# A change to a kernel

A Trainium2 kernel in raw Bass. Each change is traced through the code before it is run; then its result is given, and at the end why.

## The inputs

From the reference program:

~~~python
kernel_name = 'mk_early_fusion_d2_tok_img256_r4_ecc6dc'
~~~

The reference program's inputs, by name, type and shape:

~~~text
x: float32 [8, 1, 1024, 64]
txt: float32 [8, 32, 64]
L0_tok_d_gamma_batched: float32 [1024, 1024]
L0_tok_Wq: float32 [64, 64]
L0_tok_bq: float32 [64]
L0_tok_Wk: float32 [64, 64]
L0_tok_bk: float32 [64]
L0_tok_Wv: float32 [64, 64]
L0_tok_bv: float32 [64]
L0_tok_Wo: float32 [64, 64]
L0_tok_bo: float32 [64]
L0_tok_prelu_a: float32 []
L0_attn_qkv_w: float32 [64, 192]
L0_attn_qkv_b: float32 [192]
L0_attn_proj_w: float32 [64, 64]
L0_attn_proj_b: float32 [64]
L0_attn_rpb_table: float32 [127, 8]
L0_ffn_gate_w: float32 [64, 16]
L0_ffn_gate_b: float32 [16]
L0_ffn_w1: float32 [16, 64, 128]
L0_ffn_b1: float32 [16, 128]
L0_ffn_w2: float32 [16, 128, 64]
L0_ffn_b2: float32 [16, 64]
L0_ffn_gamma: float32 [64]
L0_ffn_beta: float32 [64]
L1_attn_Wq: float32 [64, 64]
L1_attn_Wkv: float32 [128, 64]
L1_attn_Wproj: float32 [64, 64]
L1_attn_bproj: float32 [64]
L1_ffn_ln1_w: float32 [64]
L1_ffn_ln2_w: float32 [64]
L1_ffn_wq: float32 [64, 64]
L1_ffn_wk: float32 [32, 64]
L1_ffn_wv: float32 [32, 64]
L1_ffn_wo: float32 [64, 64]
L1_ffn_router_w: float32 [8, 64]
L1_ffn_w1: float32 [8, 170, 64]
L1_ffn_w2: float32 [8, 64, 170]
L1_ffn_w3: float32 [8, 170, 64]
~~~

## The kernel

This version passes the check below. Parts that the changes do not touch are left out, as marked.

~~~python
from contextlib import ExitStack
import numpy as np
import concourse.bass as bass
from concourse import mybir
F32 = mybir.dt.float32
BF16 = mybir.dt.bfloat16
U32 = mybir.dt.uint32
ALU = mybir.AluOpType
ACT = mybir.ActivationFunctionType
AX = mybir.AxisListType
P = 128
B = 8
TX = 1024
TT = 32
N = TX + TT
C = 64
NT = 9
FULL = 8
NPAD = NT * P
# ... lines 20 to 24 left out
class Names:
    def __init__(self, nc, ctx, const, stage):
        self.nc, self.ctx, self.const, self.stage = nc, ctx, const, stage
        self.side = ("left", "right")[const["building"] % 2]
    def sb(self, name, shape, dt=F32):
        return self.ctx.enter_context(self.nc.sbuf_tensor(f"{self.stage}_{name}", shape, dt, side=self.side))
    def sems(self, *names):
        held, made = self.const["held"][self.const["building"]]
        new = [held.enter_context(self.nc.semaphore(f"{self.stage}_{n}")) for n in names]
        made.extend(new)
        return new
    def pool_dma(self, const, n):
        return [const["ctx"].enter_context(self.nc.semaphore(f"{self.stage}_pool_dma{i}")) for i in range(n)]
def enter(eng, const, who):
    no, done = const["no"], const["done"]
# ... lines 40 to 54 left out
    no = const["no"]
# ... lines 56 to 60 left out
    numbers = sorted(sem.num for sem in const["held"][no - 2][1])
# ... lines 62 to 71 left out
    no = const["no"]
    fetch = const["fetch"].pop(no + 1, None)
# ... lines 74 to 83 left out
    fetch = const["fetch"].pop(const["no"], None)
    if fetch is not None:
        fetch(sp)
def rows(t):
    return P if t < FULL else TT
def apart(eng, const):
    eng.sem_inc(const["passed"], 1)
def build_constants(nc, const):
    with ExitStack() as ctx:
        zeroed, made = (const["ctx"].enter_context(nc.semaphore(n)) for n in ("cst_zeroed", "cst_made"))
# ... lines 94 to 103 left out
def at_least(eng, sem, value):
    if not isinstance(value, int) or value > 0:
        eng.wait_ge(sem, value)
def by_two(eng, step):
    step(0, 0, True, False)
    for it in range(0, (B - 2) // 2):
        for u in range(2):
            step(it * 2 + (1 + u), (1 + u) % 2, False, False)
    step(B - 1, (B - 1) % 2, False, True)
def two_ahead(eng, step):
    for it in range(0, (B - 2) // 2):
# ... lines 115 to 118 left out
def arrived(eng, sems, b, par, n=1):
    eng.wait_ge(sems[par], (b // 2 + 1) * 16 * n if isinstance(b, int) else (b - par) * 8 * n + 16 * n)
def token_mix(nc, a, const, ps, h_out):
# ... lines 122 to 125 left out
    ACC, SIDE = (2, 3), (5, 6, 7)
    QK_BANK, V_BANK = (7, 5, 6, 7), 5
    with ExitStack() as ctx:
        nm = Names(nc, ctx, const, "mix")
# ... lines 130 to 134 left out
        wf = nm.sb("wf", [P, V0 + C])
        wr = nm.sb("wr", [P, V0 + C])
        wA = nm.sb("wA", [P, V0 + C], BF16)
        wB = nm.sb("wB", [P, V0 + C], BF16)
        wC = nm.sb("wC", [P, V0 + C], BF16)
# ... lines 140 to 145 left out
        xs = nm.sb("xs", [P, nt, 4, C], BF16)
        x1 = nm.sb("x1", [P, TX], BF16)
        x2 = nm.sb("x2", [P, TX], BF16)
# ... lines 149 to 161 left out
        res = nm.sb("res", [P, nt, C])
# ... lines 163 to 166 left out
        S = dict(zip(names, nm.sems(*names)))
# ... lines 168 to 172 left out
        def beside(b, par, first, last, n, end_parts, front_parts):
# ... lines 174 to 176 left out
            for at, part in front_parts:
# ... lines 178 to 183 stand in the diff
            enter(sp, const, "sp")
            sp.dma_start(wvT[:, :], a["L0_tok_WvT2"]).then_inc(S["w_in"], 16)
            sp.dma_start(wo[:, :], a["L0_tok_Wo"]).then_inc(S["w_in"], 16)
            sp.dma_start(bvb[:, :], a["L0_tok_bv_cols"]).then_inc(S["w_in"], 16)
            for r in range(2):
                half = slice(r * C, (r + 1) * C)
                sp.dma_start(wf[half, 0:V0], a["L0_tok_wqqkk"]).then_inc(S["w_in"], 16)
# ... lines 191 to 194 left out
            def load(b, par):
                sp.dma_start(x[:, par, :, :], a["x"][bass.ds(b, 1), 0].rearrange("b (t p) c -> p (b t) c", p=P))\
                    .then_inc(x_in[par], 16)
# ... lines 198 to 202 left out
            def store(b):
                sp.wait_ge(S["res_made"], b + 1)
                sp.dma_start(h_img[bass.ds(b, 1), 0:TX, :].rearrange("b (t p) c -> p (b t) c", p=P), res[:, :, :])\
                    .then_inc(S["stored"], 16)
# ... lines 207 to 223 left out
            def front(b, par):
                pool.wait_ge(S["hi_made"], b + 1)
                pool.tensor_tensor(xrest[:, :, :], x[:, par, :, :], xs[:, :, 0, :], ALU.subtract).then_inc(S["rest_made"], 1)
                pool.wait_ge(S["mid_made"], b + 1)
                pool.tensor_tensor(xs[:, :, 2, :], xrest[:, :, :], xs[:, :, 1, :], ALU.subtract).then_inc(S["low_made"], 1)
# ... lines 229 to 293 left out
            def step(b, par, first, last):
                for n in range(NS):
                    scores(b, par, n + 2, last)
                    if n % 2:
                        weigh(b, par, n // 2)
                    beside(b, par, first, last, n, end_parts, front_parts)
# ... lines 300 to 336 left out
                def mid(i):
                    act.wait_ge(S["qrest_made"], b * 4 + i + 1)
                    dst = mid2[:, i, :] if i < 2 else kB[:, par, (i % 2) * BANK:(i % 2 + 1) * BANK]
                    act.activation(dst, rest2[:, i, :], ACT.Identity).then_inc(S["qmid_made"], 1)
# ... lines 341 to 381 left out
        def _(dve):
            enter(dve, const, "dve")
            def rest(i):
                def part(b, par):
                    dve.wait_ge(S["qhi_made"], b * 4 + i + 1)
                    src = hi2[:, i, :] if i < 2 else kA[:, par, (i % 2) * BANK:(i % 2 + 1) * BANK]
                    dve.scalar_tensor_tensor(rest2[:, i, :], ps[:, QK_BANK[i], :], bqk[:, i // 2:i // 2 + 1], src, ALU.add,
                                             ALU.subtract).then_inc(S["qrest_made"], 1)
                return part
# ... lines 391 to 418 left out
            def step(b, par, first, last):
                for n in range(NS):
                    dve.wait_ge(S["s_mm"], b * NS + n + 1)
                    at_least(dve, S["pv_mm"], b * nt + n // 2 - 1)
                    dve.tensor_tensor(g[:, n % 4, :], ps[:, n % 2, :], gamT[:, n // 2, (n % 2) * BANK:(n % 2 + 1) * BANK],
                                      ALU.mult).then_inc(S["g_made"], 1)
                    beside(b, par, first, last, n, end_parts, front_parts)
# ... lines 426 to 428 left out
            dve.tensor_tensor(wr[:, :], wf[:, :], wA[:, :], ALU.subtract).then_inc(S["wr_made"], 1)
            dve.wait_ge(S["wb_made"], 1)
            dve.tensor_tensor(wC[C:P, :], wr[C:P, :], wB[C:P, :], ALU.subtract).then_inc(S["wc_made"], 1)
# ... lines 432 to 436 left out
                    .then_inc(S["gt_cp"], 1)
# ... lines 438 to 447 stand in the diff
    dve.tensor_scalar(var[:, 0:n], stats[:, 0:n, 1], LN_EPS, None, ALU.add).then_inc(var_made, 1)
    dve.wait_ge(root_made, k + 1)
    dve.reciprocal(rstd[:, 0:n], sq[:, 0:n]).then_inc(rstd_made, 1)
def heads_prep(nc, a, const, ps, h_in, qt_d, kt_d, qs_d, v_d, vt_d):
    H, D = 8, 8
    R = 64
    with ExitStack() as ctx:
        nm = Names(nc, ctx, const, "pre")
# ... lines 456 to 462 left out
        xT = nm.sb("xT", [C + 1, NPAD])
# ... lines 464 to 466 left out
        rest = nm.sb("rest", [P, 5, 2, 2 * C])
# ... lines 468 to 481 left out
        v_out = nm.sems("v_out0", "v_out1")
# ... lines 483 to 487 left out
        def parts(x, m, slot0, n, step=1):
# ... lines 489 to 500 stand in the diff
            first_loads(sp, const)
            sp.wait_ge(zeroed, 6)
            def load(b, par):
                arrived_rows(sp, b)
                src = h_b[bass.ds(b, 1), :, :]
                sp.dma_start(h[:, par, 0:FULL, :], src[:, 0:TX, :].rearrange("b (t p) c -> p (b t) c", p=P)).then_inc(h_in_s[par], 16)
                for r in (0, TT):
                    sp.dma_start(h[r:r + TT, par, FULL, :], src[:, TX:N, :].rearrange("b n c -> (b n) c")).then_inc(h_in_s[par], 16)
# ... lines 509 to 657 left out
        def _(dve):
# ... lines 659 to 695 left out
            def low(b, m):
                n = tiles(m)
                for s, (x, got, slot, has) in enumerate(((qs, 5, 5, 3), (ks, 0, 0, 2))):
                    dve.wait_ge((qmid_made, kmid_made)[s], b * NB + m + 1)
                    dve.tensor_tensor(parts(x, m, slot, 1)[:, :, 0, :],
                                      rest[:, m, s, 0:n * C].rearrange("p (a d) -> p a d", d=D),
                                      parts(x, m, has, 1)[:, :, 0, :], ALU.subtract).then_inc(low_made, 1)
            def step(b, par, first, last):
# ... lines 704 to 724 left out
                dve.wait_ge(k_out, b * 16)
                for s, x in enumerate((qT, kT)):
                    dve.tensor_copy(x[:, :, TX:N], ps[:, 2, :].bitcast(BF16)[:, s * 4 * TT:(s + 1) * 4 * TT]
# ... lines 728 to 737 stand in the diff
    stage = "cau"
    U = 4
    PPB = kt_d.shape[1]
# ... lines 741 to 743 left out
    D = 16
    DV = D + 1
    RING, MRING, QT = 4, 3, 3
# ... lines 747 to 768 left out
    with ExitStack() as ctx:
        nm = Names(nc, ctx, const, stage)
# ... lines 771 to 786 left out
        stored = nm.pool_dma(const, 2)
# ... lines 788 to 793 left out
        def ms_rows(col):
            return ms[:, :, :].rearrange("p t (s r) -> p t s r", r=P)[:, :, :, col]
        def body(eng, step):
# ... lines 797 to 804 stand in the diff
            def load(it, u):
                bi, pp = pair_of(it, u)
                if pp == 0:
                    arrived_heads(sp, (it * U + u) // PPB)
                for dst, src in ((qT[:, u, :, :], qt_d[bi, pp].rearrange("b w p n -> p (b w) n")),
# ... lines 810 to 812 left out
                    sp.dma_start(dst, src).then_inc(loads[u], 16)
            for u in range(U):
                load(0, u)
            for it in range(1, IT):
# ... lines 817 to 822 stand in the diff
            pool.memset(mask_kq[:, :], 0.0).then_inc(set_up, 1)
# ... lines 824 to 1004 left out
        def _(dve):
# ... lines 1006 to 1010 left out
            def make(k, u):
# ... lines 1012 to 1030 left out
                dve.tensor_tensor(ms_rows(RM + 2), mrest[:, :, :], ms_rows(RM + 1), ALU.subtract).then_inc(c_made, 1)
            def step(it, last):
                for u in range(U - 1 if last else U):
# ... lines 1034 to 1042 stand in the diff
    U, PPB = 4, 4
    pairs = B * PPB
    IT = pairs // U
    D = 8
    DV = D + 1
    QT, MRING, PRING = 2, 3, 4
# ... lines 1049 to 1063 left out
    with ExitStack() as ctx:
        nm = Names(nc, ctx, const, stage)
# ... lines 1066 to 1086 left out
        stored = nm.pool_dma(const, 2)
        loads = nm.sems("load0", "load1", "load2", "load3")
# ... lines 1089 to 1092 left out
        def body(eng, step):
# ... lines 1094 to 1104 stand in the diff
            first_loads(sp, const)
            def load(it, u):
                if u == 0:
                    arrived_heads(sp, it)
                bi = bass.ds(it, 1)
# ... lines 1110 to 1120 left out
            for u in range(U):
                load(0, u)
            for it in range(1, IT):
# ... lines 1124 to 1129 stand in the diff
# ... lines 1130 to 1311 left out
        def _(dve):
# ... lines 1313 to 1326 left out
            def make(k, u):
# ... lines 1328 to 1352 left out
                dve.tensor_tensor(ms_rows(2), mrest[:, :, :], ms_rows(1), ALU.subtract).then_inc(c_made, 1)
            def step(it, last):
                for u in range(U - 1 if last else U):
# ... lines 1356 to 1610 stand in the diff
MK = B * N // MN
EN = MN // 2
def moe(nc, a, const, ps, stage, relu, E, h_in, outer, h_out, gate_w, gate_b, norm_w, w1_d, b1_d, w3_d, w2_d, b2_d,
# ... lines 1614 to 1616 left out
    NW = 1 if relu else 2
    WC = NW * hidden
# ... lines 1619 to 1630 left out
    with ExitStack() as ctx:
        nm = Names(nc, ctx, const, stage)
        wf = nm.sb("wf", [P, WC])
# ... lines 1634 to 1652 left out
        x1 = nm.sb("x1", [P, 2, EN])
# ... lines 1654 to 1681 left out
        res = nm.sb("res", [P, MT, C])
# ... lines 1683 to 1688 left out
        S = dict(zip(names, nm.sems(*names)))
        h_sem = nm.sems("h_in0", "h_in1")
        block = const["block"]
        WB, SIDE, ACC = 4, 6, 7
# ... lines 1693 to 1708 left out
        def rows_of(d, k, s):
            return d[bass.ds(k * MN + s * EN, EN), :].rearrange("(t p) c -> p t c", p=P)
        def tiles_of(t, s):
            return t.rearrange("p (t s) c -> p s t c", s=2)[:, s, :, :]
# ... lines 1713 to 1718 stand in the diff
                if not relu:
                    sp.dma_start(wf[r:r + C, hidden:2 * hidden], w3_d).then_inc(S["w_in"], 16)
            if relu:
                sp.dma_start(gbias[:, :], gate_b.rearrange("(o c) -> o c", o=1).broadcast_to([P, E])).then_inc(S["vec_in"], 16)
                for i, n in enumerate(("L0_ffn_gamma", "L0_ffn_beta")):
                    sp.dma_start(gb[:, i, :], a[n].rearrange("(o c) -> o c", o=1).broadcast_to([P, C])).then_inc(S["vec_in"], 16)
# ... lines 1725 to 1731 stand in the diff
            first_loads(sp, const)
            def load(k, par):
                arrived_rows(sp, ((k + 1) * MN - 1) // N)
                for s in range(2):
                    sp.dma_start(tiles_of(h[:, par, :, :], s), rows_of(h_in, k, s)).then_inc(h_sem[par], 16)
# ... lines 1737 to 1757 left out
            def store(k):
                sp.wait_ge(S["res_made"], k + 1)
                for s in range(2):
                    sp.dma_start(rows_of(h_out, k, s), tiles_of(res[:, :, :], s)).then_inc(S["stored"], 16)
# ... lines 1762 to 1811 left out
            def step(k, par, first, last):
                for n in range(NH):
                    beside(k, par, first, last, n, end_parts, route_parts)
# ... lines 1815 to 1966 left out
        def _(dve):
# ... lines 1968 to 2129 left out
            if relu:
                dve.wait_ge(S["rows_in"], NROWS)
                for x in range(3):
# ... lines 2133 to 2136 left out
                    if x < 2:
                        dve.tensor_tensor(b2[:, (x + 1) % 2, :, :], b2[:, x % 2, :, :], b2s[:, x, :, :], ALU.subtract)\
                            .then_inc(S["b2_rest"], 1)
# ... lines 2140 to 2147 stand in the diff
    UN = 3 * EP
    HID = UN * P
    MT, EN = 8, BANK
# ... lines 2151 to 2165 left out
    with ExitStack() as ctx:
        nm = Names(nc, ctx, const, stage)
# ... lines 2168 to 2182 left out
        x1 = nm.sb("x1", [P, 2, EN])
# ... lines 2184 to 2205 left out
        res = nm.sb("res", [P, MT, C])
# ... lines 2207 to 2210 left out
        S = dict(zip(names, nm.sems(*names)))
# ... lines 2212 to 2230 left out
        def column(n):
# ... lines 2232 to 2244 stand in the diff
            first_loads(sp, const)
            def load(j, par):
                arrived_rows(sp, (j * 2 * EN + 2 * en(j) - 1) // N)
                for s in range(2):
                    sp.dma_start(tiles_of(h[:, par, :, :], j, s), rows_of(h_in, j, s)).then_inc(h_sem[par], 16)
# ... lines 2250 to 2261 left out
            def store(j):
                sp.wait_ge(S["side_read"], use_no["y_turn", j] + 1)
                for s in range(2):
                    sp.dma_start(rows_of(h_out, j, s), tiles_of(res[:, :, :], j, s)).then_inc(S["stored"], 16)
# ... lines 2266 to 2442 left out
                dve.tensor_reduce(ssum[:, 0:mt(j)], sqr[:, 0:mt(j), :], AX.X, ALU.add).then_inc(S["sum_made"], 1)
# ... lines 2444 to 2531 left out
def linear_attn(nc, a, const, ps, h_in, o_d):
    H, D = 8, 8
    DV = D + 1
    with ExitStack() as ctx:
        nm = Names(nc, ctx, const, "lin")
# ... lines 2537 to 2543 left out
        xT = nm.sb("xT", [C, N])
# ... lines 2545 to 2559 left out
        S = dict(zip(names, nm.sems(*names)))
        S.update(zip(("stored",), nm.pool_dma(const, 1)))
        h_sem = nm.sems("h_in0", "h_in1")
# ... lines 2563 to 2574 stand in the diff
            first_loads(sp, const)
            sp.wait_ge(S["zeroed"], 1)
            def load(b, par):
                arrived_rows(sp, b)
# ... lines 2579 to 2591 stand in the diff
            pool.memset(h[:, :, FULL, :], 0.0).then_inc(S["zeroed"], 1)
            pool.memset(va[:, :, C:C + 1], 1.0).then_inc(S["ones_set"], 1)
            tidy(pool, const)
            for b in range(0, B):
                pool.wait_ge(S["o_cp"], b * 3 + 3)
                pool.dma_start(o_d[bass.ds(b, 1), 0].rearrange("b r n -> (b r) n"), o[:, :]).then_inc(S["stored"], 16)
# ... lines 2598 to 2676 left out
        def _(dve):
# ... lines 2678 to 2729 left out
                    .then_inc(S["cb_made"], 1)
# ... lines 2731 to 2738 stand in the diff
    HR = HQ + HK
    with ExitStack() as ctx:
        nm = Names(nc, ctx, const, "cpr")
# ... lines 2742 to 2753 left out
        xT = nm.sb("xT", [C, NPAD])
# ... lines 2755 to 2773 left out
        S = dict(zip(names, nm.sems(*names)))
        S["v_out"], *u_out = nm.pool_dma(const, 3)
        h_sem = nm.sems("h_in0", "h_in1")
        qk_out = nm.sems("qk_out0", "qk_out1")
# ... lines 2778 to 2780 left out
        TILES = [(0, 4), (4, 8), (8, 9)]
        XT, QKV, TURN = 0, 2, 5
# ... lines 2783 to 2786 left out
        def copied(n):
            b, c = divmod(n, NTURN)
            e = TURNS[c][2]
            return S[f"{e}_cp"], b * len(by_engine[e]) + by_engine[e].index(c) + 1
# ... lines 2791 to 2802 stand in the diff
            first_loads(sp, const)
            sp.wait_ge(S["zeroed"], 5)
            def load(b, par):
                arrived_rows(sp, b)
                bi = bass.ds(b, 1)
                sp.dma_start(h[:, par, 0:FULL, :], h_b[bi, 0:TX, :].rearrange("b (t p) c -> p (b t) c", p=P)).then_inc(h_sem[par], 16)
                for r in (0, TT):
                    sp.dma_start(h[r:r + TT, par, FULL, :], h_b[bi, TX:N, :].rearrange("b n c -> (b n) c")).then_inc(h_sem[par], 16)
            def step(b, par, more):
                bi = bass.ds(b, 1)
# ... lines 2813 to 2965 left out
        def _(dve):
# ... lines 2967 to 3061 left out
            measure(1, 1)
# ... lines 3063 to 3072 stand in the diff
    f = np.outer(np.arange(n, dtype=np.float32), inv)
# ... lines 3074 to 3090 left out
    rest = np.zeros((rows_, experts_, C), np.float32)
# ... lines 3092 to 3126 left out
def program(nc, a, out):
    with ExitStack() as ctx:
        ps = ctx.enter_context(nc.psum_tensor("ps", [P, 8, BANK], F32))
        const = {
            "eye": ctx.enter_context(nc.sbuf_tensor("eye", [P, P], F32)),
            "eye16": ctx.enter_context(nc.sbuf_tensor("eye16", [P, P], BF16)),
            "ctx": ctx,
# ... lines 3134 to 3140 stand in the diff
        hid = [dram(f"hidden_{i}", [B * N, C]) for i in range(5)]
# ... lines 3142 to 3146 left out
        o_d = dram("o_d", [B, 2, 8 * 9, N])
# ... lines 3148 to 3155 left out
        stages = (
            token_mix(nc, a, const, ps, hid[0]),
            heads_prep(nc, a, const, ps, hid[0], qt_d, kt_d, qs_d, v_d, vt_d),
            attend_heads(nc, a, const, ps, qt_d, kt_d, qs_d, v_d, vt_d, o_d, a["corner"]),
            project(nc, a, const, ps, "prj", 8, 8, o_d, a["L0_attn_proj_w"], a["L0_attn_proj_b"], hid[0], hid[1]),
            moe(nc, a, const, ps, "mo0", True, 16, hid[1], None, hid[2], a["L0_ffn_gate_w"], a["L0_ffn_gate_b"], None,
# ... lines 3162 to 3178 left out
        for no in range(len(stages)):
            if no > 0:
                next(stages[no - 1], None)
# ... lines 3182 to 3188 stand in the diff
        for no in range(len(stages) - 2, len(stages)):
            const["held"][no][0].close()
# ... lines 3191 to 3204 left out
~~~

## The check

Each version is built for the chip and then run in the instruction-level simulator with its race detector on. The run must end, and the outputs must be finite and agree with the reference within bounds. A version can fail by a data race, a semaphore race, a deadlock, NaN or inf, wrong values, a read of memory that it has not written, or a refusal by the build. The simulator fills memory that was never written with NaN and refuses most reads of bytes that still belong to an earlier tile.

## Change 1, to the kernel above

~~~diff
--- before.py
+++ after.py
@@ -178,6 +178,11 @@
                 if at == n and not last:
                     part(b + 1, 1 - par)
         NW = 16 * 12
+        def ready(sp, b):
+            sp.wait_ge(S["stored"], 16 * (b + 1))
+            if b == 0:
+                sp.wait_ge(S["txt_out"], 16)
+        const["ready_of"][const["building"]] = ready
         yield None
         @block.sync
         def _(sp):
@@ -438,10 +443,6 @@
             dve.wait_ge(S["gt_cp"], NS)
             by_two(dve, step)
             activate(B - 1, (B - 1) % 2)
-        def ready(sp, b):
-            sp.wait_ge(S["stored"], 16 * (b + 1))
-            if b == 0:
-                sp.wait_ge(S["txt_out"], 16)
         yield ready
 def ln_scale(dve, stats, var, rstd, sq, sems, k, n):
     var_made, root_made, rstd_made = sems
@@ -489,12 +490,17 @@
             t = x[:, 2 * m:2 * m + tiles(m), :].rearrange("p t (h r) -> p (t h) r", r=R)
             t = t[:, :, (1 + slot0) * D:7 * D].rearrange("p a (s d) -> p a s d", d=D)
             return t[:, :, 0:(n - 1) * step + 1:step, :]
+        arrived_rows = const["ready_of"][const["building"] - 1]
+        def ready(sp, b):
+            for x in (q_out, k_out, vt_out, qs_out):
+                sp.wait_ge(x, 16 * (b + 1))
+            sp.wait_ge(v_out[b % 2], 64 * (b // 2 + 1))
+        const["ready_of"][const["building"]] = ready
         def fetch(sp):
             sp.dma_start(w[0:C, :], a["L0_attn_qkv_w"]).then_inc(w_in, 16)
             sp.dma_start(w[C:C + 1, :], a["L0_attn_qkv_b"].rearrange("(o c) -> o c", o=1)).then_inc(w_in, 16)
             sp.dma_start(t126[:, :], a["L0_attn_rpb_table"][126:127, :].broadcast_to([P, H])).then_inc(t_in, 16)
         yield fetch
-        arrived_rows = const["ready"]
         @block.sync
         def _(sp):
             enter(sp, const, "sp")
@@ -728,10 +734,6 @@
                                     .rearrange("p (u n) -> p u n", u=4)).then_inc(tail_cp, 1)
             norm(0, 0)
             by_two(dve, step)
-        def ready(sp, b):
-            for x in (q_out, k_out, vt_out, qs_out):
-                sp.wait_ge(x, 16 * (b + 1))
-            sp.wait_ge(v_out[b % 2], 64 * (b // 2 + 1))
         yield ready
 MASKED = -1e30
 def attend_causal(nc, a, const, ps, qt_d, kt_d, v_d, vt_d, o_d):
@@ -797,8 +799,12 @@
             for it in range(0, IT - 1):
                 step(it, False)
             step(IT - 1, True)
+        arrived_heads = const["ready_of"][const["building"] - 1]
+        def ready(sp, b):
+            for x in stored:
+                sp.wait_ge(x, 32 * PPB * (b + 1))
+        const["ready_of"][const["building"]] = ready
         yield None
-        arrived_heads = const["ready"]
         @block.sync
         def _(sp):
             enter(sp, const, "sp")
@@ -817,6 +823,7 @@
                 for u in range(U):
                     sp.wait_ge(pv_mm, (it * U + u + 1 - U) * NG)
                     load(it, u)
+            ahead(sp, const)
         @block.gpsimd
         def _(pool):
             enter(pool, const, "pool")
@@ -1034,9 +1041,6 @@
                     make(it * U + u + 1, (u + 1) % U)
             make(0, 0)
             body(dve, step)
-        def ready(sp, b):
-            for x in stored:
-                sp.wait_ge(x, 32 * PPB * (b + 1))
         yield ready
 def attend_heads(nc, a, const, ps, qt_d, kt_d, qs_d, v_d, vt_d, o_d, corner):
     stage = "att"
@@ -1094,11 +1098,15 @@
             for it in range(0, IT - 1):
                 step(it, False)
             step(IT - 1, True)
+        arrived_heads = const["ready_of"][const["building"] - 1]
+        def ready(sp, b):
+            for x in stored:
+                sp.wait_ge(x, 32 * PPB * (b + 1))
+        const["ready_of"][const["building"]] = ready
         def fetch(sp):
             sp.dma_start(t126[:, :], a["L0_attn_rpb_table"][126:127, :].broadcast_to([P, 8])).then_inc(t_in, 16)
             sp.dma_start(craw[:, :, :], corner).then_inc(t_in, 16)
         yield fetch
-        arrived_heads = const["ready"]
         @block.sync
         def _(sp):
             enter(sp, const, "sp")
@@ -1124,6 +1132,7 @@
                 for u in range(U):
                     sp.wait_ge(pv_mm, (it * U + u + 1 - U) * NG)
                     load(it, u)
+            ahead(sp, const)
         @block.gpsimd
         def _(pool):
             enter(pool, const, "pool")
@@ -1356,255 +1365,196 @@
                     make(it * U + u + 1, (u + 1) % U)
             make(0, 0)
             body(dve, step)
-        def ready(sp, b):
-            for x in stored:
-                sp.wait_ge(x, 32 * PPB * (b + 1))
         yield ready
 def project(nc, a, const, ps, stage, heads, D, o_d, w_in_d, bias_d, res_d, h_out, least=None):
     NO = o_d.shape[1]
     DV = D + 1
     HR = heads * DV
+    KW = C if bias_d is None else C + 1
     with ExitStack() as ctx:
         nm = Names(nc, ctx, const, stage)
         o = nm.sb("o", [HR, 2, NO, N])
-        den = nm.sb("den", [P, NT, heads])
-        osum = nm.sb("osum", [HR, 2, N])
-        rden = nm.sb("rden", [P, NT, heads])
-        att = nm.sb("att", [P, NT, C])
-        arest = nm.sb("arest", [P, NT, C])
-        xs = nm.sb("xs", [P, 2, NT, 4, C], BF16)
-        x1 = nm.sb("x1", [P, NPAD], BF16)
-        x2 = nm.sb("x2", [P, NPAD], BF16)
-        wf = nm.sb("wf", [P, C])
-        wr = nm.sb("wr", [P, C])
-        wA = nm.sb("wA", [P, C], BF16)
-        wB = nm.sb("wB", [P, C], BF16)
-        wC = nm.sb("wC", [P, C], BF16)
-        bias = nm.sb("bias", [P, C])
+        osum = nm.sb("osum", [HR, 2, N]) if NO == 2 else None
+        den = nm.sb("den", [P, 2, NT, heads])
+        rden = nm.sb("rden", [P, 2, NT, heads])
+        att = nm.sb("att", [P, 2, NT, C])
+        xT = nm.sb("xT", [P, 2, N])
+        w = nm.sb("w", [P, C])
         res = nm.sb("res", [P, 2, NT, C])
-        resb = nm.sb("resb", [P, NT, C])
-        hn = nm.sb("hn", [P, NT, C])
-        names = ("w_in", "wa_made", "wr_made", "wb_made", "wc_made", "tail_set", "sum_made", "ot_mm", "den_made",
-                 "rden_made", "att_made", "hi_made", "rest_made", "mid_made", "low_made", "xt_mm", "xt_cp", "resb_made",
-                 "y_mm", "hn_made", "stored")
-        S = dict(zip(names, nm.sems(*names)))
+        hn = nm.sb("hn", [P, 2, NT, C])
+        S = dict(zip(("w_in", "one_set", "sum_made", "ot_mm", "den_made", "rden_made", "att_made", "xt_mm", "xt_cp", "y_mm",
+                      "hn_made"),
+                     nm.sems("w_in", "one_set", "sum_made", "ot_mm", "den_made", "rden_made", "att_made", "xt_mm", "xt_cp",
+                             "y_mm", "hn_made")))
         o_in = nm.sems("o_in0", "o_in1")
         res_in = nm.sems("res_in0", "res_in1")
-        tail_in = nm.sems("tail_in0", "tail_in1")
+        stored = nm.sems("stored0", "stored1")
         block = const["block"]
+        XT, Y = 2, 5
         SPAN = [(0, 7), (7, 8), (8, 9)]
         res_b = res_d.rearrange("(b n) c -> b n c", n=N)
         out_b = h_out.rearrange("(b n) c -> b n c", n=N)
-        NW = 16 * (3 if bias_d is not None else 2)
+        parts = ((0, C), (C, HR)) if HR % 8 else ((0, HR),)
+        arrived_heads = const["ready_of"][const["building"] - 1]
+        def load(sp, b, par):
+            arrived_heads(sp, b)
+            if NO == 2:
+                at_least(sp, S["sum_made"], b - 1)
+            else:
+                at_least(sp, S["ot_mm"], b - 1)
+            for r0, r1 in parts:
+                sp.dma_start(o[r0:r1, par, :, :], o_d[bass.ds(b, 1), :, r0:r1, :].rearrange("b e r n -> r (b e) n"))\
+                    .then_inc(o_in[par], 16)
+        def load_rows(sp, b, par):
+            bi = bass.ds(b, 1)
+            at_least(sp, S["hn_made"], (b - 1) * 2)
+            sp.dma_start(res[:, par, 0:FULL, :], res_b[bi, 0:TX, :].rearrange("b (t p) c -> p (b t) c", p=P)).then_inc(res_in[par], 16)
+            sp.dma_start(res[0:TT, par, FULL, :], res_b[bi, TX:N, :].rearrange("b n c -> (b n) c")).then_inc(res_in[par], 16)
         def fetch(sp):
-            for r in (0, C):
-                sp.dma_start(wf[r:r + C, :], w_in_d).then_inc(S["w_in"], 16)
+            load(sp, 0, 0)
+            sp.dma_start(w[0:C, :], w_in_d).then_inc(S["w_in"], 16)
             if bias_d is not None:
-                sp.dma_start(bias[:, :], bias_d.rearrange("(o c) -> o c", o=1).broadcast_to([P, C])).then_inc(S["w_in"], 16)
+                sp.dma_start(w[C:KW, :], bias_d.rearrange("(o c) -> o c", o=1)).then_inc(S["w_in"], 16)
+            load_rows(sp, 0, 0)
+            load(sp, 1, 1)
+            load_rows(sp, 1, 1)
+        def ready(sp, b):
+            if b > 0:
+                sp.wait_ge(stored[1 - b % 2], 32 * ((b - 1) // 2 + 1))
+            sp.wait_ge(stored[b % 2], 32 * (b // 2 + 1))
+        const["ready_of"][const["building"]] = ready
         yield fetch
-        arrived_heads = const["ready"]
         @block.sync
         def _(sp):
             enter(sp, const, "sp")
             first_loads(sp, const)
-            sp.wait_ge(S["tail_set"], 3)
-            def load(b, par):
-                arrived_heads(sp, b)
-                at_least(sp, S["sum_made"], b - 1)
-                sp.dma_start(o[:, par, :, :], o_d[bass.ds(b, 1)].rearrange("b e r n -> r (b e) n")).then_inc(o_in[par], 16)
-            def load_rows(b, par):
-                bi = bass.ds(b, 1)
-                at_least(sp, S["hn_made"], (b - 1) * 2)
-                sp.dma_start(res[:, par, 0:FULL, :], res_b[bi, 0:TX, :].rearrange("b (t p) c -> p (b t) c", p=P)).then_inc(res_in[par], 16)
-                sp.dma_start(res[0:TT, par, FULL, :], res_b[bi, TX:N, :].rearrange("b n c -> (b n) c")).then_inc(tail_in[par], 16)
-            def store(b):
+            def store(b, par):
                 bi = bass.ds(b, 1)
                 sp.wait_ge(S["hn_made"], b * 2 + 2)
-                sp.dma_start(out_b[bi, 0:TX, :].rearrange("b (t p) c -> p (b t) c", p=P), hn[:, 0:FULL, :]).then_inc(S["stored"], 16)
-                sp.dma_start(out_b[bi, TX:N, :].rearrange("b n c -> (b n) c"), hn[0:TT, FULL, :]).then_inc(S["stored"], 16)
-            for b in range(2):
-                load(b, b)
-                load_rows(b, b)
-            load(2, 0)
-            for it in range(0, (B - 4) // 2):
-                for u in range(2):
-                    b = it * 2 + u
-                    load(b + 3, 1 - u)
-                    store(b)
-                    load_rows(b + 2, u)
-            load(B - 1, 1)
-            for b in range(B - 4, B):
+                sp.dma_start(out_b[bi, 0:TX, :].rearrange("b (t p) c -> p (b t) c", p=P), hn[:, par, 0:FULL, :]).then_inc(stored[par], 16)
+                sp.dma_start(out_b[bi, TX:N, :].rearrange("b n c -> (b n) c"), hn[0:TT, par, FULL, :]).then_inc(stored[par], 16)
+            load(sp, 2, 0)
+            for b in range(B):
+                if b + 3 < B:
+                    load(sp, b + 3, (b + 1) % 2)
                 if b == B - 1:
                     ahead(sp, const)
-                store(b)
+                store(b, b % 2)
                 if b + 2 < B:
-                    load_rows(b + 2, b % 2)
+                    load_rows(sp, b + 2, b % 2)
         @block.gpsimd
         def _(pool):
             enter(pool, const, "pool")
-            pool.memset(att[:, FULL, :], 0.0).then_inc(S["tail_set"], 1)
-            for par in range(2):
-                pool.memset(res[:, par, FULL, :], 0.0).then_inc(S["tail_set"], 1)
-            def rest(b, par):
-                pool.wait_ge(S["hi_made"], b + 1)
-                at_least(pool, S["low_made"], b)
-                pool.tensor_tensor(arest[:, :, :], att[:, :, :], xs[:, par, :, 0, :], ALU.subtract).then_inc(S["rest_made"], 1)
-            def low(b, par):
-                pool.wait_ge(S["mid_made"], b + 1)
-                pool.tensor_tensor(xs[:, par, :, 2, :], arest[:, :, :], xs[:, par, :, 1, :], ALU.subtract).then_inc(S["low_made"], 1)
-            def back(b, par):
-                if bias_d is not None:
-                    arrived(pool, res_in, b, par)
-                    arrived(pool, tail_in, b, par)
-                    at_least(pool, S["hn_made"], b * 2)
-                    pool.tensor_tensor(resb[:, :, :], res[:, par, :, :], bias[:, :].unsqueeze(1).broadcast_to([P, NT, C]),
-                                       ALU.add).then_inc(S["resb_made"], 1)
-            def step(b, par, first, last):
-                rest(b, par)
-                if not first:
-                    back(b - 1, 1 - par)
-                low(b, par)
+            if bias_d is not None:
+                pool.memset(xT[C:KW, :, :], 1.0).then_inc(S["one_set"], 1)
+                pool.wait_ge(S["one_set"], 1)
+            def add_parts(b, par):
+                arrived(pool, o_in, b, par, len(parts))
+                at_least(pool, S["ot_mm"], b - 1)
+                at_least(pool, S["sum_made"], b)
+                pool.tensor_tensor(osum[:, par, :], o[:, par, 0, :], o[:, par, 1, :], ALU.add).then_inc(S["sum_made"], 1)
+            if NO == 2:
+                add_parts(0, 0)
             tidy(pool, const)
-            pool.wait_ge(S["w_in"], NW)
-            pool.wait_ge(S["tail_set"], 3)
-            by_two(pool, step)
-            back(B - 1, (B - 1) % 2)
-            pool.wait_ge(S["low_made"], B)
-            if bias_d is not None:
-                pool.wait_ge(S["resb_made"], B)
+            if NO == 2:
+                for b in range(1, B):
+                    add_parts(b, b % 2)
+                pool.wait_ge(S["sum_made"], B)
         @block.tensor
         def _(pe):
             enter(pe, const, "pe")
             def front(b, par):
-                pe.wait_ge(S["sum_made"], b + 1)
+                if NO == 2:
+                    pe.wait_ge(S["sum_made"], b + 1)
+                else:
+                    arrived(pe, o_in, b, par, len(parts))
                 at_least(pe, S["att_made"], b * 3)
                 for t in range(NT):
-                    mm = pe.transpose(ps[0:rows(t), t // 7, (t % 7) * HR:(t % 7 + 1) * HR],
-                                      osum[:, par, t * P:t * P + rows(t)], const["eye"][0:HR, 0:HR])
+                    src = osum[:, par, t * P:t * P + rows(t)] if NO == 2 else o[:, par, 0, t * P:t * P + rows(t)]
+                    mm = pe.transpose(ps[0:rows(t), t // 7, (t % 7) * HR:(t % 7 + 1) * HR], src,
+                                      const["eye"][0:HR, 0:HR])
                 mm.then_inc(S["ot_mm"], 1)
-            def stacks(b, par):
-                pe.wait_ge(S["low_made"], b + 1)
+            def turn(b, par):
                 at_least(pe, S["xt_cp"], b * 3)
-                for s in range(2):
-                    for t in range(FULL):
-                        mm = pe.transpose(ps[:, 2 + s, :].bitcast(BF16)[:, t * P:(t + 1) * P],
-                                          xs[:, par, t, 2 * s:2 * s + 2, :].rearrange("p s c -> p (s c)"), const["eye16"][:, :])
-                    mm.then_inc(S["xt_mm"], 1)
-                for s in range(2):
-                    mm = pe.transpose(ps[:, 4, :].bitcast(BF16)[:, s * P:(s + 1) * P],
-                                      xs[:, par, FULL, 2 * s:2 * s + 2, :].rearrange("p s c -> p (s c)"), const["eye16"][:, :])
-                mm.then_inc(S["xt_mm"], 1)
+                for t in range(NT):
+                    if t in (0, 7, 8):
+                        pe.wait_ge(S["att_made"], b * 3 + (0, 7, 8).index(t) + 1)
+                    mm = pe.transpose(ps[0:C, XT + t // 4, (t % 4) * P:(t % 4) * P + rows(t)], att[0:rows(t), par, t, :],
+                                      const["eye"][0:rows(t), 0:rows(t)])
+                    if t % 4 == 3 or t == NT - 1:
+                        mm.then_inc(S["xt_mm"], 1)
             def back(b, par):
-                pe.wait_ge(S["xt_cp"], b * 3 + 3)
                 at_least(pe, S["hn_made"], b * 2)
                 for t in range(NT):
-                    for i, (x, w) in enumerate(((x1, wA), (x1, wB), (x2, wC))):
-                        mm = pe.matmul(ps[:, 5 + t // 8, (t % 8) * C:(t % 8 + 1) * C], x[:, t * P:(t + 1) * P], w[:, :],
-                                       start=i == 0, stop=i == 2)
-                mm.then_inc(S["y_mm"], 1)
-            def step(b, par, first, last):
-                if not first:
-                    stacks(b - 1, 1 - par)
-                if not last:
-                    front(b + 1, 1 - par)
-                if not first:
-                    back(b - 1, 1 - par)
-            pe.wait_ge(S["wc_made"], 2)
+                    if t % 4 == 0:
+                        pe.wait_ge(S["xt_cp"], b * 3 + t // 4 + 1)
+                    bank, col = Y + t // FULL, t % FULL * C
+                    mm = pe.matmul(ps[0:rows(t), bank, col:col + C], xT[0:KW, par, t * P:t * P + rows(t)], w[0:KW, :],
+                                   start=True, stop=True)
+                    if t >= FULL - 1:
+                        mm.then_inc(S["y_mm"], 1)
+            pe.wait_ge(S["w_in"], 16 * (1 if bias_d is None else 2))
+            if bias_d is not None:
+                pe.wait_ge(S["one_set"], 1)
             front(0, 0)
-            by_two(pe, step)
-            stacks(B - 1, (B - 1) % 2)
+            for b in range(B):
+                turn(b, b % 2)
+                if b + 1 < B:
+                    front(b + 1, (b + 1) % 2)
+                if b > 0:
+                    back(b - 1, (b - 1) % 2)
             back(B - 1, (B - 1) % 2)
         @block.scalar
         def _(act):
             enter(act, const, "act")
-            def hi(b, par):
-                act.wait_ge(S["att_made"], b * 3 + 3)
-                at_least(act, S["xt_mm"], (b - 1) * 3)
-                act.activation(xs[:, par, :, 0:4:3, :], att[:, :, :].unsqueeze(2).broadcast_to([P, NT, 2, C]), ACT.Identity)\
-                    .then_inc(S["hi_made"], 1)
-            def mid(b, par):
-                act.wait_ge(S["rest_made"], b + 1)
-                act.activation(xs[:, par, :, 1, :], arest[:, :, :], ACT.Identity).then_inc(S["mid_made"], 1)
-            def back(b, par):
-                at_least(act, S["y_mm"], b)
-                for s, x in enumerate((x1, x2)):
-                    act.wait_ge(S["xt_mm"], b * 3 + s + 1)
-                    act.activation(x[:, 0:TX], ps[:, 2 + s, :].bitcast(BF16), ACT.Identity).then_inc(S["xt_cp"], 1)
-                act.wait_ge(S["xt_mm"], b * 3 + 3)
-                act.activation(x1[:, TX:NPAD], ps[:, 4, :].bitcast(BF16)[:, 0:P], ACT.Identity)
-                act.activation(x2[:, TX:NPAD], ps[:, 4, :].bitcast(BF16)[:, P:2 * P], ACT.Identity).then_inc(S["xt_cp"], 1)
-            def step(b, par, first, last):
-                hi(b, par)
-                if not first:
-                    back(b - 1, 1 - par)
-                mid(b, par)
-            act.wait_ge(S["w_in"], NW)
-            act.activation(wA[:, :], wf[:, :], ACT.Identity).then_inc(S["wa_made"], 1)
-            act.activation(wC[0:C, :], wf[0:C, :], ACT.Identity).then_inc(S["wc_made"], 1)
-            act.wait_ge(S["wr_made"], 1)
-            act.activation(wB[:, :], wr[:, :], ACT.Identity).then_inc(S["wb_made"], 1)
-            act.wait_ge(S["tail_set"], 3)
-            by_two(act, step)
-            back(B - 1, (B - 1) % 2)
+            for b in range(B):
+                par = b % 2
+                at_least(act, S["y_mm"], (b - 1) * 2)
+                for c in range(3):
+                    n = min(4 * P, N - 4 * c * P)
+                    act.wait_ge(S["xt_mm"], b * 3 + c + 1)
+                    act.activation(xT[0:C, par, 4 * c * P:4 * c * P + n], ps[0:C, XT + c, 0:n], ACT.Identity).then_inc(S["xt_cp"], 1)
         @block.vector
         def _(dve):
             enter(dve, const, "dve")
-            def add_parts(b, par):
-                arrived(dve, o_in, b, par)
-                at_least(dve, S["ot_mm"], b - 1)
-                if NO == 2:
-                    dve.tensor_tensor(osum[:, par, :], o[:, par, 0, :], o[:, par, 1, :], ALU.add).then_inc(S["sum_made"], 1)
-                else:
-                    dve.tensor_copy(osum[:, par, :], o[:, par, 0, :]).then_inc(S["sum_made"], 1)
             def front(b, par):
                 dve.wait_ge(S["ot_mm"], b + 1)
+                at_least(dve, S["xt_mm"], (b - 1) * 3)
+                gots = [ps[0:rows(t0), t0 // 7, (t0 % 7) * HR:(t0 % 7 + t1 - t0) * HR].rearrange("p (a d) -> p a d", d=DV)
+                        for t0, t1 in SPAN]
+                srcs = [got[:, :, D] for got in gots]
+                if least is not None:
+                    for i, (t0, t1) in enumerate(SPAN):
+                        safe = den[0:rows(t0), par, t0:t1, :].rearrange("p t h -> p (t h)")
+                        dve.tensor_scalar(safe, srcs[i], least, None, ALU.max).then_inc(S["den_made"], 1)
+                        srcs[i] = safe
+                for i, (t0, t1) in enumerate(SPAN):
+                    if least is not None:
+                        dve.wait_ge(S["den_made"], b * 3 + i + 1)
+                    dve.reciprocal(rden[0:rows(t0), par, t0:t1, :].rearrange("p t h -> p (t h)"), srcs[i]).then_inc(S["rden_made"], 1)
                 for i, (t0, t1) in enumerate(SPAN):
                     n = rows(t0)
-                    got = ps[0:n, t0 // 7, (t0 % 7) * HR:(t0 % 7 + t1 - t0) * HR].rearrange("p (a d) -> p a d", d=DV)
-                    src = got[:, :, D]
-                    if least is not None:
-                        src = den[0:n, t0:t1, :].rearrange("p t h -> p (t h)")
-                        dve.tensor_scalar(src, got[:, :, D], least, None, ALU.max).then_inc(S["den_made"], 1)
-                        dve.wait_ge(S["den_made"], b * 3 + i + 1)
-                    dve.reciprocal(rden[0:n, t0:t1, :].rearrange("p t h -> p (t h)"), src).then_inc(S["rden_made"], 1)
-                at_least(dve, S["rest_made"], b)
-                for i, (t0, t1) in enumerate(SPAN):
-                    n = rows(t0)
-                    got = ps[0:n, t0 // 7, (t0 % 7) * HR:(t0 % 7 + t1 - t0) * HR].rearrange("p (a d) -> p a d", d=DV)
                     dve.wait_ge(S["rden_made"], b * 3 + i + 1)
-                    dve.tensor_tensor(att[0:n, t0:t1, :].rearrange("p t (h d) -> p (t h) d", d=D), got[:, :, 0:D],
-                                      rden[0:n, t0:t1, :].rearrange("p t h -> p (t h)").unsqueeze(2)
+                    dve.tensor_tensor(att[0:n, par, t0:t1, :].rearrange("p t (h d) -> p (t h) d", d=D), gots[i][:, :, 0:D],
+                                      rden[0:n, par, t0:t1, :].rearrange("p t h -> p (t h)").unsqueeze(2)
                                       .broadcast_to([n, (t1 - t0) * heads, D]), ALU.mult).then_inc(S["att_made"], 1)
             def back(b, par):
-                dve.wait_ge(S["y_mm"], b + 1)
-                if bias_d is not None:
-                    dve.wait_ge(S["resb_made"], b + 1)
-                    more = resb[:, :, :]
-                else:
-                    arrived(dve, res_in, b, par)
-                    arrived(dve, tail_in, b, par)
-                    more = res[:, par, :, :]
-                at_least(dve, S["stored"], b * 32)
-                dve.tensor_tensor(hn[:, 0:FULL, :], ps[:, 5, :].rearrange("p (t c) -> p t c", c=C), more[:, 0:FULL, :],
+                arrived(dve, res_in, b, par, 2)
+                if b >= 2:
+                    dve.wait_ge(stored[par], 32 * (b // 2))
+                dve.wait_ge(S["y_mm"], b * 2 + 1)
+                dve.tensor_tensor(hn[:, par, 0:FULL, :], ps[:, Y, :].rearrange("p (t c) -> p t c", c=C), res[:, par, 0:FULL, :],
                                   ALU.add).then_inc(S["hn_made"], 1)
-                dve.tensor_tensor(hn[0:TT, FULL, :], ps[0:TT, 6, 0:C], more[0:TT, FULL, :], ALU.add).then_inc(S["hn_made"], 1)
-            def step(b, par, first, last):
-                if not last:
-                    add_parts(b + 1, 1 - par)
-                    front(b + 1, 1 - par)
-                if not first:
-                    back(b - 1, 1 - par)
-            dve.wait_ge(S["wa_made"], 1)
-            dve.tensor_tensor(wr[:, :], wf[:, :], wA[:, :], ALU.subtract).then_inc(S["wr_made"], 1)
-            dve.wait_ge(S["wb_made"], 1)
-            dve.tensor_tensor(wC[C:P, :], wr[C:P, :], wB[C:P, :], ALU.subtract).then_inc(S["wc_made"], 1)
-            dve.wait_ge(S["tail_set"], 3)
-            add_parts(0, 0)
+                dve.wait_ge(S["y_mm"], b * 2 + 2)
+                dve.tensor_tensor(hn[0:TT, par, FULL, :], ps[0:TT, Y + 1, 0:C], res[0:TT, par, FULL, :], ALU.add)\
+                    .then_inc(S["hn_made"], 1)
             front(0, 0)
-            by_two(dve, step)
+            for b in range(B):
+                if b + 1 < B:
+                    front(b + 1, (b + 1) % 2)
+                if b > 0:
+                    back(b - 1, (b - 1) % 2)
             back(B - 1, (B - 1) % 2)
-        def ready(sp, b):
-            sp.wait_ge(S["stored"], 32 * (b + 1))
         yield ready
 MT = 6
 MN = MT * P
@@ -1713,6 +1663,10 @@
         NVEC = 16 * (3 if relu else 1)
         NROWS = 16 * (1 + (1 if hidden % P else 0) + (7 if relu else 0))
         NEND = 16 * (2 if relu else 4)
+        arrived_rows = const["ready_of"][const["building"] - 1]
+        def ready(sp, b):
+            sp.wait_ge(S["stored"], 32 * (((b + 1) * N - 1) // MN + 1))
+        const["ready_of"][const["building"]] = ready
         def fetch(sp):
             for r in (0, C):
                 sp.dma_start(wf[r:r + C, 0:hidden], w1_d).then_inc(S["w_in"], 16)
@@ -1725,7 +1679,6 @@
             else:
                 sp.dma_start(nw[:, :], norm_w.rearrange("(o c) -> o c", o=1).broadcast_to([P, C])).then_inc(S["vec_in"], 16)
         yield fetch
-        arrived_rows = const["ready"]
         @block.sync
         def _(sp):
             enter(sp, const, "sp")
@@ -2140,8 +2093,6 @@
             steps(dve, step)
             for _, part in end_parts:
                 part(MK - 1, (MK - 1) % 2)
-        def ready(sp, b):
-            sp.wait_ge(S["stored"], 32 * (((b + 1) * N - 1) // MN + 1))
         yield ready
 def expert_units(nc, a, const, ps, stage, h_in, outer, h_out, gate_w, norm_w, w1_d, w3_d, w2_d, sel_d):
     E, EP, E3 = 8, 4, 24
@@ -2232,13 +2183,13 @@
             q, i = divmod(n % UN, 3)
             return ((2 * q + i) if i < 2 else E + q) * P
         NROWS = 16
+        arrived_rows = const["ready_of"][const["building"] - 1]
         def fetch(sp):
             for r in (0, C):
                 sp.dma_start(w13[r:r + C, 0, :], w1_d).then_inc(S["w_in"], 16)
                 sp.dma_start(w13[r:r + C, 1, :], w3_d).then_inc(S["w_in"], 16)
             sp.dma_start(nw[:, :], norm_w.rearrange("(o c) -> o c", o=1).broadcast_to([P, C])).then_inc(S["vec_in"], 16)
         yield fetch
-        arrived_rows = const["ready"]
         @block.sync
         def _(sp):
             enter(sp, const, "sp")
@@ -2563,12 +2514,15 @@
         block = const["block"]
         h_b = h_in.rearrange("(b n) c -> b n c", n=N)
         TILES = [(0, 4), (4, 8), (8, 9)]
+        arrived_rows = const["ready_of"][const["building"] - 1]
+        def ready(sp, b):
+            sp.wait_ge(S["stored"], 16 * (b + 1))
+        const["ready_of"][const["building"]] = ready
         def fetch(sp):
             sp.dma_start(wq[:, :], a["L1_attn_WqT"]).then_inc(S["w_in"], 16)
             sp.dma_start(wkv[:, :], a["L1_attn_WkvT"]).then_inc(S["w_in"], 16)
             sp.dma_start(block_of[:, :, :], a["block_of"]).then_inc(S["w_in"], 16)
         yield fetch
-        arrived_rows = const["ready"]
         @block.sync
         def _(sp):
             enter(sp, const, "sp")
@@ -2579,13 +2533,14 @@
                 bi = bass.ds(b, 1)
                 sp.dma_start(h[:, par, 0:FULL, :], h_b[bi, 0:TX, :].rearrange("b (t p) c -> p (b t) c", p=P)).then_inc(h_sem[par], 16)
                 sp.dma_start(h[0:TT, par, FULL, :], h_b[bi, TX:N, :].rearrange("b n c -> (b n) c")).then_inc(h_sem[par], 16)
-            def step(b, par, ahead):
-                if ahead:
+            def step(b, par, more):
+                if more:
                     sp.wait_ge(S["xn_made"], (b + 1) * NT)
                     load(b + 2, par)
             load(0, 0)
             load(1, 1)
             two_ahead(sp, step)
+            ahead(sp, const)
         @block.gpsimd
         def _(pool):
             enter(pool, const, "pool")
@@ -2731,8 +2686,6 @@
             measure(0, 0)
             norm(0, 0)
             by_two(dve, step)
-        def ready(sp, b):
-            sp.wait_ge(S["stored"], 16 * (b + 1))
         yield ready
 def causal_prep(nc, a, const, ps, h_in, u_d, qt_d, kt_d, v_d, vt_d):
     HQ, HK, D = 4, 2, 16
@@ -2791,12 +2744,17 @@
         def slots(x, slot0, n, step=1):
             t = x[:, :, :, :].rearrange("p t h r -> p (t h) r")[:, :, slot0 * D:6 * D]
             return t.rearrange("p a (s d) -> p a s d", d=D)[:, :, 0:(n - 1) * step + 1:step, :]
+        arrived_rows = const["ready_of"][const["building"] - 1]
+        def ready(sp, b):
+            sp.wait_ge(qk_out[b % 2], 32 * (b // 2 + 1))
+            sp.wait_ge(S["v_out"], 48 * (b + 1))
+            sp.wait_ge(u_out[b % 2], 32 * (b // 2 + 1))
+        const["ready_of"][const["building"]] = ready
         def fetch(sp):
             for dst, src in ((w[:, :], a["L1_ffn_wqkvT"]), (nw[:, :], a["L1_ffn_ln1_w"].rearrange("(c o) -> c o", o=1)),
                              (cos[:, :, :], a["rope_cos"]), (sin[:, :, :], a["rope_sin"])):
                 sp.dma_start(dst, src).then_inc(S["w_in"], 16)
         yield fetch
-        arrived_rows = const["ready"]
         @block.sync
         def _(sp):
             enter(sp, const, "sp")
@@ -3063,10 +3021,6 @@
             norm1(1, 1)
             for b in range(B):
                 step(b, b % 2, b == 0, b == B - 1)
-        def ready(sp, b):
-            sp.wait_ge(qk_out[b % 2], 32 * (b // 2 + 1))
-            sp.wait_ge(S["v_out"], 48 * (b + 1))
-            sp.wait_ge(u_out[b % 2], 32 * (b // 2 + 1))
         yield ready
 def _rope(n, d):
     inv = 1.0 / 10000.0 ** (np.arange(0, d, 2, dtype=np.float32) / d)
@@ -3134,7 +3088,7 @@
             "passed": ctx.enter_context(nc.semaphore("passed")),
             "tidied": ctx.enter_context(nc.semaphore("tidied")),
             "done": {x: ctx.enter_context(nc.semaphore(f"done_{x}")) for x in ENGINES},
-            "held": {}, "fetch": {}, "ready": None, "building": 0, "no": 0,
+            "held": {}, "fetch": {}, "ready_of": {}, "building": 0, "no": 0,
         }
         def dram(name, shape, dt=F32):
             return nc.dram_tensor(name, shape, dt, kind="Internal").ap()
@@ -3182,7 +3136,7 @@
             if no + 1 < len(stages):
                 build(no + 1)
             const["no"] = no
-            const["ready"] = next(stages[no])
+            next(stages[no])
             if no > 1:
                 const["held"][no - 2][0].close()
         next(stages[-1], None)
~~~

### Trace

1. Hunks in order.
- token_mix: `ready` moves before `yield None` and is stored in `ready_of[building]`.
- heads_prep, attend_causal, attend_heads, moe, linear_attn, causal_prep: the same move; `arrived_*` is now taken from `ready_of[building - 1]`. expert_units only takes it.
- attend_causal, attend_heads, linear_attn: `ahead(sp, const)` added at the end of the sync body; linear_attn's parameter `ahead` becomes `more`.
- project: rewritten. The bf16 splits `xs`, `x1`, `x2`, `wA`..`wC` go, along with `bias`, `resb` and `tail_in`. `xT` and `w` in fp32 arrive; `att`, `hn`, `den`, `rden` become two deep. The sum moves to Pool. `stored` becomes two semaphores. `fetch` now loads `o` and `res` for b = 0 and 1.
- program: `"ready": None` becomes `"ready_of": {}`, and `next(stages[no])` drops its result.

2. Names. Can a consumer read `ready_of` before it is written? Both accesses sit before the first yield, which `build(no + 1)` runs, and stage k-1 is built before stage k. Each `ready` is a closure over names its own stage makes before that yield (`S`, `stored`, `qk_out`, `u_out`, `v_out`). In linear_attn the nested `step` no longer shadows `ahead`, and `two_ahead` calls it by position. expert_units registers no entry; the end of the stage list is left out, so its successor, if any, is unseen.

3. The early fetch. `load(sp, 0, 0)` runs `arrived_heads(sp, 0)` on the sync queue of the previous stage. That waits on stores issued by that stage's Pool, and the sync engine has already issued all loads by then (`load(it, u)` for every it; `two_ahead` for linear_attn), so nothing the Pool needs is behind the wait. Inside `load`, `at_least(..., b - 1)` is -1 and 0, hence no wait; `load_rows` has -2 and 0. The overlaid SBUF belongs to the stage two before project. Its output DMAs have landed, since sync passed `arrived_heads` or `arrived_rows` for every b while loading. Whether its compute engines are finished is the job of `ahead`, whose body is left out; it already guarded the weight writes on the same side.

4. `res_d` in the fetch. For prj this is hid[0], written by token_mix. Sync waited for every batch of it in heads_prep, on the same instruction stream, so those bytes have landed. For the later calls the arguments are left out.

5. `o_in` and `o`. Load 2 goes to slot 0 and needs sum_made >= 1 (NO = 2) or ot_mm >= 1 (NO = 1). Either consumer first waited o_in[0] >= 16 * len(parts), so two loads never mix on one semaphore. In the loop, b = 0 gives load(3, 1) with count 2, b = 4 gives load(7, 1) with count 6, and b = 5 gives none. HR = 72 is one part. HR = 68 gives rows 0..64 and 64..68, two increments, and `arrived(..., len(parts))` scales by 2. The counts agree.

6. `osum`. Pool writes slot b%2 after ot_mm >= b-1, so the transposes of b-2 have ended. PE reads after sum_made >= b+1. Operands are SBUF only, legal for GpSimd. Where NO = 1, `osum` is None and every use is guarded.

7. Banks 0 and 1. Seven transposes of 72 fp32 use 2016 bytes of 2048. DVE reads after ot_mm b+1, and PE rewrites after att_made >= 3b for batch b, once all three products of b-1 have read them. The reciprocals precede those products behind rden_made waits.

8. Banks 2..4. `turn` increments xt_mm after t = 3, 7, 8. ACT then reads bank 2 while PE writes bank 3, which are different banks. Turn b+1 needs xt_cp >= 3(b+1). ACT widths are 512, 512 and 32, exactly the columns written. The `att` slot is rewritten after xt_mm >= 3(b-1), which is turn b-2 finished.

9. `xT` and the product. Row 64 is memset by Pool before one_set, and rows 0..63 come from ACT. ACT for b waits y_mm >= 2(b-1), so back(b-2) is done with the slot. PE reads rows 0:65 against `w[0:65]`, both fp32 and starting at partition 0; w_in >= 32 covers both loads with a bias, 16 without. The output is 64 columns per tile, eight tiles filling bank 5 and the tail in bank 6. Every matmul has start=True, and the Trainium skill's PSUM page says that clears bits rather than data, so earlier tiles in bank 5 stand. DVE reads bank 5 after 2b+1 and bank 6 after 2b+2, and PE returns after hn_made >= 2b.

10. `hn`, `res`, stores. DVE for b = 2 waits stored[0] >= 32, for b = 7 stored[1] >= 96. Store(b) follows hn_made 2b+2. `ready(7)` waits 128 on both; `ready(2)` waits stored[1] >= 32 and stored[0] >= 64. load_rows(2) waits hn_made >= 2, and `arrived(..., 2)` asks 32 per use. Only rows 0:TT of the tail are read, so the dropped memsets leave no unwritten read.

11. Is there a cycle? PE runs front(0), turn(0), front(1), turn(1), front(2), back(0). DVE runs front(0), front(1), front(2), back(0). DVE front(2) needs ot_mm 3 and xt_mm 3, both before PE's back(0), and PE front(2) needs att_made 6 from DVE front(1). A middle trip, b = 4: load(7) needs front(5) at most, which stands behind back(2) on PE; that needs hn_made 4, from DVE back(1), which has no store to await. The last trip has only back(7) left. Pool's `add_parts(0, 0)` before `tidy` needs only fetched data. No cycle appears.

12. Removed waits. PE formerly waited `wc_made` 2, which ordered it after ACT and DVE had entered; now front(0) is gated by Pool and DMA alone. Can it write banks 0 and 1 while the previous stage's ACT or DVE still reads them? Likewise turn(0) may write bank 2 before ACT has entered. The line that would close this is `enter(pe, const, "pe")`, which takes the per-engine `done` semaphores; its body is left out, so this stays the exposed place without a shown fault.

13. Space and precision. Project falls from about 55 KB to 49 KB per partition and from 27 semaphores to 17. An fp32 product replaces the three-part bf16 one, so accuracy should not suffer.

14. Weighing. No printed line shows a fault in counts, banks, slots or shapes. The riskiest new access is PE's first write of banks 0 to 4 without the former ACT/DVE gate, closed only by `enter`; next is the early write of `o` and `res`, closed by `ahead`. Should either fail to cover it, a data race would come first. The forecast is a pass.

Verdict before the run: it passes the check (chance of passing: 70 in 100).

### Result

The version failed with a data race.

~~~text
RaceCondition: Single-core race (core 0)
WRITE(cpr_qs) without proper synchronization with prior op READ(lin_o) that updates lin_pool_dma0 to 128, but this WRITE only waited on lin_pool_dma0 >= 112 since its last clear or decrement (256 increments before that are not counted). The prior op is SDMA packets on SWDGE queue 0 (qPoolDynamic) engines 0,1,2,3,4,5,6,7,8,9,10,11,12,13,14 (#135 on engine 0).
Prior Instruction I-28592 :  PL DMACopy wait:S[lin_o_cp]>=24 out=[dt.float32@l_d_set+532224:[[1056, 72], [1, 1056]]] in=[dt.float32@lin_o_set:[[1056, 72], [1, 1056]]] queue=qPoolDynamic mode=Copy oob_is_err=True cce_op=AluOpType.bypass single_packet=False ant_dge_precooked=False  update:S[lin_pool_dma0]+=16
Current Instruction I-30805 :  PL Memset out=[dt.bfloat16@cpr_qs_set:[[4608, 128], [1, 4608]]] mode=Const constant=0  update:S[cpr_zeroed]++1
~~~

## Trying a fix

Pool's memset of `cpr_qs` overwrites `lin_o` while linear_attn's last store may still read it. That store, b = 7, waits `lin_o_cp` >= 24 and lifts `lin_pool_dma0` to 8 * 16 = 128. The memset's 112 covers seven stores; it likely comes from a left-out wait before `o` is refilled. In project, sync's `load(7)` waits for 128, but that orders sync, not Pool. The removed `pool.wait_ge(S["low_made"], B)` brought that order to Pool through the sums of loaded `o`. Where NO = 1, the rewritten Pool body does nothing after `tidy`, so Pool runs into causal_prep. Pool needs a last wait behind `load(7)`: `ot_mm` >= B comes after PE's `o_in` wait. Where NO = 2, `add_parts` already waits on `o_in`. One branch serves every NO = 1 call.

~~~diff
--- before.py
+++ after.py
@@ -1461,4 +1461,6 @@
                     add_parts(b, b % 2)
                 pool.wait_ge(S["sum_made"], B)
+            else:
+                pool.wait_ge(S["ot_mm"], B)
         @block.tensor
         def _(pe):
~~~

PE adds one to `ot_mm` per batch, so 8 is reached, after `o_in` of batch 7 and thus after sync's wait for 128. Pool then enters causal_prep ordered behind the store. After `tidy` nothing in project needs Pool, so no cycle should arise, and no space or semaphore is added. The left-out `enter`, `tidy` and `ahead`, and faults in later stages that the early stop hid, remain the risk. A pass is likelier than not. Chance of passing: 77 in 100.

The patched version passed the check.

The run confirms that Pool lacked a wait behind linear_attn's last store; it was not made on a chip. The patch cures the fault and keeps the change's aims. It gives up Pool's early entry into the next stage where `NO` is 1; a wait on `o_in` would also do. "After `tidy` nothing in project needs Pool" is true only there: with `NO` 2, PE needs `sum_made`. The try credits `pool.wait_ge(S["low_made"], B)` with the old order, but that wait is on Pool's own subtraction. `rest(7)` had already waited for `hi_made` >= 8, which ACT raises after `att_made`, and so after `o_in` of batch 7. The `project` call between linear_attn and causal_prep is left out. That `NO` is 1 there is read from the message, whose offset 532224 is 7 * 72 * 1056, one part per batch. The run reported no other fault.

## Why change 1 failed

The deciding rule is the one the race detector's message applies: a later engine instruction that overwrites what a DMA reads must be ordered behind the DMA's completion, even on the engine that issued it. Before the change, Pool's wait on `hi_made` in `rest` carried that order, by way of `o_in`. A chip is exposed too. An early memset could put zeros into batch 7 of `l_d`; the timing there is not run.

The trace in hindsight. Step 12 set out to list removed waits but took only PE's `wc_made`. It missed Pool's waits on `hi_made` and `mid_made` in `rest` and `low`, which went with the bf16 splits.

Step 6 closed with "Where NO = 1, `osum` is None and every use is guarded". It checked the name but not what the guard leaves Pool to wait for, which is nothing from `o_in`.

Step 3 said that output DMAs had landed because sync had waited. That holds for sync's own later instructions; by itself it gives Pool no order. Its remark that `ahead` "already guarded the weight writes" does not fit project on the printed lines: attend_heads, linear_attn and attend_causal gained their `ahead` call only in this change.

No step followed Pool from one project call into the stage after it, though `Names` shows the alternating sides and linear_attn's printed Pool loop ends on an unawaited `dma_start`. Step 14 therefore ranked PE's banks and the early fetch first; the message names neither.

To carry over. When a rewrite takes an engine's work or waits out of a stage, or out of one branch of it, follow that engine into the next stage that reuses the SBUF. Check that some remaining wait still carries the completion of the earlier stage's DMAs on those bytes, even of one that the engine issued itself.
